# A change to a kernel

A Trainium2 kernel in Tile. Each change is traced through the code before it is run; then its result is given, and at the end why.

## The inputs

From the reference program:

~~~python
kernel_name = 'mk_seq_postln_d1_jaxref_r4_233e1b'
_drawn_inputs = setup_inputs
def setup_inputs(seed: int=0):
    np.random.seed(seed)
    _w = jnp.asarray
    def _L0_attn_setup():
        import jax, jax.numpy as jnp
        import numpy as np
        D_MODEL = 512
        HEADS = 16
        HEAD_DIM = D_MODEL // HEADS
        key = jax.random.key(seed)
        k1, k2, k3 = jax.random.split(key, 3)
        B, S = (1, 512)
        x = jax.random.normal(k1, (B, S, D_MODEL), dtype=jnp.float32)
        Wqkv_w = jax.random.normal(k2, (D_MODEL + 2 * HEAD_DIM, D_MODEL), dtype=jnp.float32) * D_MODEL ** (-0.5)
        Wqkv_b = jnp.zeros((D_MODEL + 2 * HEAD_DIM,), dtype=jnp.float32)
        out_w = jax.random.normal(k3, (D_MODEL, D_MODEL), dtype=jnp.float32) * D_MODEL ** (-0.5)
        out_b = jnp.zeros((D_MODEL,), dtype=jnp.float32)
        return {'x': x, 'Wqkv_w': Wqkv_w, 'Wqkv_b': Wqkv_b, 'out_w': out_w, 'out_b': out_b}
    _L0_attn_in = _L0_attn_setup()
    def _L0_ffn_setup():
        import jax, jax.numpy as jnp
        import numpy as np
        B, S, D, E, FF, TOPK = (4, 512, 512, 8, 128, 2)
        key = jax.random.key(seed)
        k0, k1, k2, k3, k4 = jax.random.split(key, 5)
        x = jax.random.normal(k0, (B, S, D), dtype=jnp.float32)
        router_w = jax.random.normal(k1, (E, D), dtype=jnp.float32) * 0.02
        w1 = jax.random.normal(k2, (E, D, FF), dtype=jnp.float32) * 0.02
        w2 = jax.random.normal(k3, (E, FF, D), dtype=jnp.float32) * 0.02
        w3 = jax.random.normal(k4, (E, D, FF), dtype=jnp.float32) * 0.02
        return {'x': x, 'router_w': router_w, 'w1': w1, 'w2': w2, 'w3': w3}
    _L0_ffn_in = _L0_ffn_setup()
    _d = {'L0_attn_x': _L0_attn_in['x'], 'L0_attn_Wqkv_w': _L0_attn_in['Wqkv_w'], 'L0_attn_Wqkv_b': _L0_attn_in['Wqkv_b'], 'L0_attn_out_w': _L0_attn_in['out_w'], 'L0_attn_out_b': _L0_attn_in['out_b'], 'L0_ffn_router_w': _L0_ffn_in['router_w'], 'L0_ffn_w1': _L0_ffn_in['w1'], 'L0_ffn_w2': _L0_ffn_in['w2'], 'L0_ffn_w3': _L0_ffn_in['w3']}
    _x0 = _d['L0_attn_x']
    _d['L0_attn_x'] = jax.random.normal(jax.random.fold_in(jax.random.key(seed), 1), (2, 2048, 512), dtype=_x0.dtype)
    del _x0
    return _d
def setup_inputs(seed=0):
    import zlib
    import numpy as np
    out = dict(_drawn_inputs(seed))
    spreads = {'L0_attn_Wqkv_b': (0.0, 0.1), 'L0_attn_out_b': (0.0, 0.1)}
    factors = {'L0_ffn_router_w': 3.723, 'L0_ffn_w1': 3.29, 'L0_ffn_w2': 3.215, 'L0_ffn_w3': 3.214}
    for name, (base, spread) in spreads.items():
        noise = np.random.default_rng([zlib.crc32(name.encode()), seed]).standard_normal(out[name].shape)
        drawn = base * np.exp(spread * noise) if base else spread * noise
        out[name] = jnp.asarray(drawn.astype(out[name].dtype))
    for name, factor in factors.items():
        out[name] = (out[name] * factor).astype(out[name].dtype)
    return out
~~~

## The kernel

This version passes the check below.

~~~python
import math
from collections import deque
from contextlib import ExitStack
import concourse.bass as bass
import concourse.tile as tile
from concourse import mybir
from concourse._compat import with_exitstack
from concourse.masks import make_identity
F32 = mybir.dt.float32
BF16 = mybir.dt.bfloat16
U32 = mybir.dt.uint32
I32 = mybir.dt.int32
AF = mybir.ActivationFunctionType
ALU = mybir.AluOpType
AX = mybir.AxisListType
PSUM = bass.MemoryType.PSUM
P = 128
HD = 32
NG = 4
TG = 4
GT = TG * P
MASKED = -1.0e30
EPS = 1e-5
LIMIT = 1.0e20
@with_exitstack
def mqa_postln_moe_postln(
    ctx: ExitStack,
    tc: tile.TileContext,
    x: bass.AP,
    wqkv: bass.AP,
    bqkv: bass.AP,
    wout: bass.AP,
    bout: bass.AP,
    wrouter: bass.AP,
    w1: bass.AP,
    w2: bass.AP,
    w3: bass.AP,
    out: bass.AP,
):
    nc = tc.nc
    B, S, D = x.shape
    E, _, FF = w1.shape
    NHH = D // P
    NDC = D // P
    GPB = S // GT
    NGRP = B * GPB
    NT = NGRP * TG
    TPB = GPB * TG
    EB = 4
    scale = 1.0 / math.sqrt(HD)
    const = ctx.enter_context(tc.tile_pool(name="const", bufs=1))
    wts = ctx.enter_context(tc.tile_pool(name="wts", bufs=1))
    def quad(g):
        return slice(g * HD, (g + 1) * HD)
    def mm(*args, **kwargs):
        return tc.keep_in_program_order(nc.tensor.matmul(*args, **kwargs))
    def tr(*args):
        return tc.keep_in_program_order(nc.tensor.transpose(*args))
    ident = const.tile([P, P], F32, name="ident")
    make_identity(nc, ident)
    ident_b = const.tile([P, P], BF16, name="ident_b")
    nc.vector.tensor_copy(ident_b, ident)
    ones = const.tile([P, HD], F32, name="ones")
    nc.vector.memset(ones, 1.0)
    mask_qk = const.tile([P, NHH, P], BF16, name="mask_qk")
    mask_kq = const.tile([P, NHH, P], BF16, name="mask_kq")
    for m, step, ch in ((mask_qk, -1, 1), (mask_kq, 1, -1)):
        nc.gpsimd.memset(m, 0.0)
        nc.gpsimd.affine_select(
            out=m, in_=m, compare_op=ALU.is_ge, fill=MASKED, base=0,
            pattern=[[0, NHH], [step, P]], channel_multiplier=ch,
        )
    neg = const.tile([P, P], BF16, name="neg")
    nc.vector.memset(neg, 0.0)
    for g in range(NG):
        nc.vector.memset(neg[g * HD : g * HD + 2, :], -1.0)
    shifts = []
    for i in range(2):
        sh = const.tile([P, NHH, NG, HD], BF16, name=f"shift{i}")
        nc.vector.memset(sh, 0.0)
        shifts.append(sh)
    iota_e = const.tile([P, TG, E], F32, name="iota_e")
    nc.gpsimd.iota(
        iota_e, pattern=[[0, TG], [1, E]], base=0, channel_multiplier=0,
        allow_small_or_imprecise_dtypes=True,
    )
    neg_half = const.tile([P, TG], F32, name="neg_half")
    nc.vector.memset(neg_half, -0.5)
    fine = const.tile([P, NT, D // HD], F32, name="fine")
    bq_sb = const.tile([P, NHH], F32, name="bq_sb")
    bkv_sb = const.tile([P, 1], F32, name="bkv_sb")
    bo_sb = const.tile([P, D], F32, name="bo_sb")
    wqT = wts.tile([P, NDC, D], F32, name="wqT")
    wkvT = wts.tile([P, NDC, NG, HD], F32, name="wkvT")
    woT = wts.tile([P, NHH, D], F32, name="woT")
    wrT = wts.tile([P, NDC, E], F32, name="wrT")
    w1_sb = wts.tile([P, NDC, E, FF], BF16, name="w1_sb")
    w3_sb = wts.tile([P, NDC, E, FF], BF16, name="w3_sb")
    w2_sb = wts.tile([P, E, D], BF16, name="w2_sb")
    def run(full):
        es = ExitStack()
        kvp = es.enter_context(tc.tile_pool(name="kv", bufs=GPB + 1))
        grp = es.enter_context(tc.tile_pool(name="grp", bufs=2))
        x1p = es.enter_context(tc.tile_pool(name="x1p", bufs=3))
        att = es.enter_context(tc.tile_pool(name="att", bufs=2))
        ptp = es.enter_context(tc.tile_pool(name="pt", bufs=3))
        ffn = es.enter_context(tc.tile_pool(name="ffn", bufs=2))
        sml = es.enter_context(tc.tile_pool(name="sml", bufs=4))
        psc = es.enter_context(tc.tile_pool(name="psc", bufs=2, space=PSUM))
        psa = es.enter_context(tc.tile_pool(name="psa", bufs=1, space=PSUM))
        psm = es.enter_context(tc.tile_pool(name="psm", bufs=3, space=PSUM))
        def pair():
            return psc.tile([P, 2, NHH, P], F32, tag="sc", name="sc")
        def bank(dtype=F32, shape=(P, 512)):
            return psm.tile(list(shape), dtype, tag="m", name="m")
        def load_x(G):
            b, gi = divmod(G, GPB)
            xt = grp.tile([P, TG, D], F32, tag="x", name="xt")
            nc.sync.dma_start(
                xt, x[b, gi * GT : (gi + 1) * GT, :].rearrange("(t p) d -> p t d", p=P)
            )
            return xt
        def prep_weights():
            wq_n = grp.tile([P, NHH, D], F32, tag="qT", name="wq_n")
            wkv_n = ffn.tile([2 * HD, D], F32, tag="a", name="wkv_n")
            wo_n = grp.tile([P, NHH, D], F32, tag="qT", name="wo_n")
            wr_n = ffn.tile([E, D], F32, tag="a", name="wr_n")
            nc.scalar.dma_start(wkv_n, wqkv[D:, :])
            nc.scalar.dma_start(wq_n, wqkv[:D, :].rearrange("(h p) d -> p h d", p=P))
            with nc.allow_non_contiguous_dma(reason="a few hundred bias elements"):
                nc.scalar.dma_start(bq_sb, bqkv[:D].rearrange("(h p) -> p h", p=P))
                for g in range(NG):
                    lo = D + (HD if g == NG - 1 else 0)
                    nc.scalar.dma_start(
                        bkv_sb[quad(g), :], bqkv[lo : lo + HD].rearrange("(p o) -> p o", o=1)
                    )
            nc.scalar.dma_start(bo_sb, bout.partition_broadcast(P))
            nc.scalar.dma_start(wo_n, wout.rearrange("(h p) d -> p h d", p=P))
            nc.scalar.dma_start(wr_n, wrouter)
            for dc in range(NDC):
                dcs = slice(dc * P, (dc + 1) * P)
                t = bank()
                tr(t[:, : 2 * HD], wkv_n[:, dcs], ident[: 2 * HD, : 2 * HD])
                nc.vector.tensor_copy(
                    wkvT[:, dc, : NG - 1, :],
                    t[:, None, :HD].to_broadcast([P, NG - 1, HD]),
                )
                nc.vector.tensor_copy(wkvT[:, dc, NG - 1, :], t[:, HD : 2 * HD])
            for dst, src in ((wqT, wq_n), (woT, wo_n)):
                for dc in range(NDC):
                    t = bank()
                    for hh in range(NHH):
                        tr(
                            t[:, hh * P : (hh + 1) * P],
                            src[:, hh, dc * P : (dc + 1) * P], ident,
                        )
                    nc.vector.tensor_copy(dst[:, dc, :], t)
            t = bank()
            for dc in range(NDC):
                tr(t[:, dc * E : (dc + 1) * E], wr_n[:, dc * P : (dc + 1) * P], ident[:E, :E])
            nc.vector.tensor_copy(wrT, t[:, : NDC * E].rearrange("p (c e) -> p c e", c=NDC))
        def load_experts():
            for w_sb, w in ((w1_sb, w1), (w3_sb, w3)):
                for dc in range(NDC):
                    nc.gpsimd.dma_start(
                        w_sb[:, dc, :, :],
                        w[:, dc * P : (dc + 1) * P, :].rearrange("e p f -> p e f"),
                    )
            nc.gpsimd.dma_start(w2_sb, w2.rearrange("e p d -> p e d"))
        kT, v, qTs = {}, {}, {}
        def project(G, xt):
            st = {}
            def turn(t):
                if t == 0:
                    st["xT"] = grp.tile([P, NDC, GT], F32, tag="xT", name="xT", bufs=1)
                p_t = bank()
                for dc in range(NDC):
                    tr(p_t[:, dc * P : (dc + 1) * P], xt[:, t, dc * P : (dc + 1) * P], ident)
                nc.scalar.copy(
                    st["xT"][:, :, t * P : (t + 1) * P],
                    p_t.rearrange("p (c k) -> p c k", c=NDC),
                )
                nc.gpsimd.tensor_add(xt[:, t, :], xt[:, t, :], bo_sb)
            def keys():
                kT_g = kvp.tile([P, GT], F32, tag="kT", name="kT_g")
                v_g = kvp.tile([P, TG, HD], F32, tag="v", name="v_g")
                kT[G], v[G] = kT_g, v_g
                p_kv = bank()
                for dc in range(NDC):
                    mm(
                        p_kv, wkvT[:, dc, :, :].rearrange("p g d -> p (g d)"), st["xT"][:, dc, :],
                        start=(dc == 0), stop=(dc == NDC - 1),
                    )
                last = quad(NG - 1)
                vT = grp.tile([P, GT], F32, tag="vT", name="vT", bufs=1)
                nc.scalar.activation(
                    kT_g[: last.start, :], p_kv[: last.start, :], AF.Identity,
                    bias=bkv_sb[: last.start, :],
                )
                nc.scalar.activation(
                    vT[last, :], p_kv[last, :], AF.Identity, bias=bkv_sb[last, :]
                )
                nc.vector.tensor_scalar(
                    kT_g[last, :], p_kv[:HD, :], bkv_sb[:HD, :], None, ALU.add
                )
                st["vT"] = vT
            def values():
                last = quad(NG - 1)
                p_v = bank()
                for t in range(TG):
                    tr(
                        p_v[:, t * HD : (t + 1) * HD], st["vT"][last, t * P : (t + 1) * P],
                        ident[last, last],
                    )
                nc.vector.tensor_copy(
                    v[G], p_v[:, : TG * HD].rearrange("p (t d) -> p t d", t=TG)
                )
            def queries(hh):
                if hh == 0:
                    qTs[G] = grp.tile([P, TG, NHH, P], F32, tag="qT", name="qT")
                p_q = bank()
                for dc in range(NDC):
                    mm(
                        p_q, wqT[:, dc, hh * P : (hh + 1) * P], st["xT"][:, dc, :],
                        start=(dc == 0), stop=(dc == NDC - 1),
                    )
                nc.scalar.activation(
                    qTs[G][:, :, hh, :], p_q.rearrange("p (t k) -> p t k", t=TG),
                    AF.Identity, bias=bq_sb[:, hh : hh + 1],
                )
            items = [(0.5, lambda t=t: turn(t)) for t in range(TG)]
            items += [(3.4, keys)]
            items += [(3.4, lambda hh=hh: queries(hh)) for hh in range(NHH)]
            items += [(0.4, values)]
            return items
        def shift_steps(T):
            G, t = divmod(T, TG)
            b, gi = divmod(G, GPB)
            qT = qTs[G]
            n = 1 + (gi + t if full else 0)
            st = {}
            def first():
                st["pmax"] = att.tile([P, NHH, NG, GPB - 1 + TG], F32, tag="pmax", name="pmax")
            def tile_max(kt, i):
                ps = [pair() for _ in range(2)]
                diag = kt == t
                if diag:
                    for g in range(NG):
                        mm(ps[g // 2][:, g % 2, :, :], ident_b, mask_qk, start=True, stop=False)
                for hh in range(NHH):
                    for g in range(NG):
                        mm(
                            ps[g // 2][:, g % 2, hh, :], qT[quad(g), t, hh, :],
                            kT[G][quad(g), kt * P : (kt + 1) * P],
                            start=not diag, stop=not diag or hh == NHH - 1,
                        )
                for g2 in range(2):
                    nc.vector.tensor_reduce(
                        st["pmax"][:, :, 2 * g2 : 2 * g2 + 2, i].rearrange("p h g -> p g h"),
                        ps[g2], AX.X, ALU.max,
                    )
            def group_max(c, hh, i):
                ps = [pair() for _ in range(2)]
                for g in range(NG):
                    mm(
                        ps[g // 2][:, g % 2, :, :].rearrange("p h k -> p (h k)"),
                        qT[quad(g), t, hh, :], kT[b * GPB + c][quad(g), :],
                        start=True, stop=True,
                    )
                for g2 in range(2):
                    nc.vector.tensor_reduce(
                        st["pmax"][:, hh, 2 * g2 : 2 * g2 + 2, i],
                        ps[g2].rearrange("p g h k -> p g (h k)"), AX.X, ALU.max,
                    )
            def parts():
                mx = sml.tile([P, NHH, NG], F32, tag="mx", name="mx")
                nc.vector.tensor_reduce(mx, st["pmax"][:, :, :, :n], AX.X, ALU.max)
                sh = shifts[T % 2]
                nc.vector.tensor_copy(sh[:, :, :, 0], mx)
                nc.vector.tensor_sub(sh[:, :, :, 1], mx, sh[:, :, :, 0])
            def turned():
                sh = shifts[T % 2]
                p_t = bank(BF16, (P, NHH, P))
                for hh in range(NHH):
                    tr(p_t[:, hh, :], sh[:, hh, :, :].rearrange("p g d -> p (g d)"), ident_b)
                shT = att.tile([P, NHH, P], BF16, tag="shT", name="shT")
                nc.vector.tensor_copy(shT, p_t)
                shTs[T] = shT
            steps = [first, lambda: tile_max(t, 0)]
            if full:
                steps += [lambda kt=kt: tile_max(kt, 1 + kt) for kt in range(t)]
                steps += [
                    lambda c=c, hh=hh: group_max(c, hh, 1 + t + c)
                    for c in range(gi) for hh in range(NHH)
                ]
            return steps + [parts], turned
        shTs = {}
        def moments(y, mv):
            s = sml.tile([P, 6], F32, tag="st", name="st")
            nc.vector.bn_stats(s, y)
            nc.vector.bn_aggr(mv, s)
        def normalize(o, y, mv):
            r = sml.tile([P, 2], F32, tag="r", name="r")
            nc.vector.tensor_scalar(r[:, 1:2], mv[:, 1:2], EPS, None, ALU.add)
            nc.gpsimd.tensor_tensor(r[:, 0:1], r[:, 1:2], neg_half[:, 0:1], ALU.pow)
            nc.vector.tensor_scalar(r[:, 1:2], mv[:, 0:1], r[:, 0:1], -1.0, ALU.mult, ALU.mult)
            nc.scalar.activation(o, y, AF.Identity, bias=r[:, 1:2], scale=r[:, 0:1])
        x1s = {}
        def after(T, acc, c_sb, xt):
            G, t = divmod(T, TG)
            st = {}
            def sums():
                p_l = bank(F32, (P, NHH, P))
                for g in range(NG):
                    mm(p_l[quad(g), :, :], ones, acc[:, g, :, :], start=True, stop=True)
                lT = att.tile([P, D // HD, HD], F32, tag="lT", name="lT", bufs=1)
                nc.vector.transpose(
                    lT.rearrange("p a b -> p (a b)"), p_l.rearrange("p h k -> p (h k)")
                )
                nc.vector.tensor_scalar(fine[:, T, :], lT[:, :, 0], LIMIT, None, ALU.is_le)
                rl = sml.tile([P, D // HD], F32, tag="rl", name="rl")
                nc.vector.reciprocal(rl, lT[:, :, 0])
                nc.vector.tensor_copy(lT, rl[:, :, None].to_broadcast([P, D // HD, HD]))
                rT = att.tile([P, D], F32, tag="rT", name="rT", bufs=1)
                nc.vector.transpose(rT, lT.rearrange("p a b -> p (a b)"))
                ctxT = att.tile([P, NHH, P], F32, tag="ctxT", name="ctxT", bufs=1)
                nc.vector.tensor_mul(ctxT.rearrange("p h k -> p (h k)"), c_sb, rT)
                st["ctxT"] = ctxT
            def project_out():
                p_o = bank()
                for hh in range(NHH):
                    mm(
                        p_o, st["ctxT"][:, hh, :], woT[:, hh, :],
                        start=(hh == 0), stop=(hh == NHH - 1),
                    )
                if t == 0:
                    x1s[G] = x1p.tile([P, TG, D], F32, tag="x1", name="x1")
                y = x1s[G][:, t, :]
                nc.vector.tensor_add(y, p_o, xt[:, t, :])
                mv = sml.tile([P, 2], F32, tag="mv", name="mv")
                moments(y, mv)
                normalize(y, y, mv)
            return [(0.9, sums), (3.4, project_out)]
        def experts(G):
            b, gi = divmod(G, GPB)
            x1 = x1s[G]
            st = {}
            def route(t):
                if t == 0:
                    st["x1b"] = ffn.tile([P, NDC, GT], BF16, tag="x1b", name="x1b", bufs=1)
                    st["top"] = sml.tile([P, TG, 8], F32, tag="top", name="top")
                    st["idx"] = sml.tile([P, TG, 8], U32, tag="idx", name="idx")
                p_t = bank()
                for dc in range(NDC):
                    tr(p_t[:, dc * P : (dc + 1) * P], x1[:, t, dc * P : (dc + 1) * P], ident)
                x1T = ffn.tile([P, NDC, P], F32, tag="x1T", name="x1T")
                nc.scalar.copy(x1T, p_t.rearrange("p (c k) -> p c k", c=NDC))
                nc.gpsimd.tensor_copy(st["x1b"][:, :, t * P : (t + 1) * P], x1T)
                st["x1T", t] = x1T
            def score(t):
                p_r = bank()
                for dc in range(NDC):
                    mm(
                        p_r[:, :E], st["x1T", t][:, dc, :], wrT[:, dc, :],
                        start=(dc == 0), stop=(dc == NDC - 1),
                    )
                sc = sml.tile([P, E], F32, tag="sc", name="sc")
                nc.vector.tensor_copy(sc, p_r[:, :E])
                nc.vector.max(st["top"][:, t, :], sc)
                nc.vector.max_index(st["idx"][:, t, :], st["top"][:, t, :], sc)
                if t == TG - 1:
                    gates()
            def gates():
                top, idx = st["top"], st["idx"]
                w = sml.tile([P, 2, TG], F32, tag="w", name="w")
                den = sml.tile([P, TG], F32, tag="den", name="den")
                nc.vector.tensor_sub(den, top[:, :, 1], top[:, :, 0])
                nc.scalar.activation(w[:, 1, :], den, AF.Exp)
                nc.vector.tensor_scalar(den, w[:, 1, :], 1.0, 2.0, ALU.add, ALU.mult)
                nc.vector.reciprocal(w[:, 0, :], den)
                nc.vector.tensor_mul(w[:, 1, :], w[:, 1, :], w[:, 0, :])
                idf = sml.tile([P, TG, 2], F32, tag="idf", name="idf")
                nc.vector.tensor_copy(idf, idx[:, :, :2])
                gs = []
                for i in range(2):
                    gt = sml.tile([P, TG, E], F32, tag=f"gate{i}", name="gt")
                    nc.vector.tensor_tensor(
                        gt, iota_e, idf[:, :, i : i + 1].to_broadcast([P, TG, E]), ALU.is_equal
                    )
                    nc.vector.tensor_mul(gt, gt, w[:, i, :, None].to_broadcast([P, TG, E]))
                    gs.append(gt)
                nc.vector.tensor_add(gs[0], gs[0], gs[1])
                st["gate"] = gs[0]
            def up(t, j):
                if j == 0:
                    st["h", t] = ffn.tile([P, E, FF], BF16, tag="h", name="h", bufs=1)
                es_ = slice(j * EB, (j + 1) * EB)
                p1, p3 = bank(), bank()
                for p_h, w_sb in ((p1, w1_sb), (p3, w3_sb)):
                    for dc in range(NDC):
                        mm(
                            p_h, st["x1b"][:, dc, t * P : (t + 1) * P],
                            w_sb[:, dc, es_, :].rearrange("p e f -> p (e f)"),
                            start=(dc == 0), stop=(dc == NDC - 1),
                        )
                a = ffn.tile([P, EB, FF], F32, tag="a", name="a")
                af = a.rearrange("p e f -> p (e f)")
                nc.scalar.activation(af, p1, AF.Tanh, scale=0.5)
                nc.vector.scalar_tensor_tensor(af, af, 1.0, p1, ALU.add, ALU.mult)
                nc.gpsimd.tensor_mul(
                    a, a, st["gate"][:, t, es_, None].to_broadcast([P, EB, FF])
                )
                nc.vector.tensor_mul(
                    st["h", t][:, es_, :].rearrange("p e f -> p (e f)"), p3, af
                )
            def turn(t):
                p_t = bank(BF16, (P, E, P))
                for e in range(E):
                    tr(p_t[:, e, :], st["h", t][:, e, :], ident_b)
                hT = ffn.tile([P, E, P], BF16, tag="hT", name="hT")
                nc.scalar.copy(hT, p_t)
                st["hT", t] = hT
            def down(t):
                p_y = bank()
                for e in range(E):
                    mm(p_y, st["hT", t][:, e, :], w2_sb[:, e, :], start=(e == 0), stop=(e == E - 1))
                y = ffn.tile([P, D], F32, tag="y", name="y")
                nc.vector.tensor_add(y, p_y, x1[:, t, :])
                mv = sml.tile([P, 2], F32, tag="mv", name="mv")
                moments(y, mv)
                normalize(y, y, mv)
                s0 = gi * GT + t * P
                nc.sync.dma_start(out[b, s0 : s0 + P, :], y)
            items = []
            for t in range(TG + 1):
                if t < TG:
                    items.append((0.5, lambda t=t: route(t)))
                if t:
                    items.append((0.9, lambda t=t: score(t - 1)))
            for t in range(TG + 1):
                if t < TG:
                    items.append((1.7, lambda t=t: up(t, 0)))
                if t:
                    items.append((0.5, lambda t=t: turn(t - 1)))
                if t < TG:
                    items.append((1.7, lambda t=t: up(t, 1)))
                if t:
                    items.append((1.7, lambda t=t: down(t - 1)))
            return items
        def attend(T, shT, between):
            G, t = divmod(T, TG)
            b, gi = divmod(G, GPB)
            nk = gi * TG + t + 1
            qT = qTs[G]
            cs = psa.tile([P, NHH, P], F32, tag="cs", name="cs")
            st = {"acc": None}
            def scores(kt):
                Gk, tk = b * GPB + kt // TG, kt % TG
                diag = kt == nk - 1
                pT = ptp.tile([P, NG, NHH, P], F32, tag="pT", name="pT")
                ps = [pair() for _ in range(2)]
                if diag:
                    for g in range(NG):
                        mm(ps[g // 2][:, g % 2, :, :], ident_b, mask_kq, start=True, stop=False)
                for g in range(NG):
                    mm(
                        ps[g // 2][:, g % 2, :, :], kT[Gk][quad(g), tk * P : (tk + 1) * P],
                        qT[quad(g), t, :, :], start=not diag, stop=False,
                    )
                for g in range(NG):
                    mm(
                        ps[g // 2][:, g % 2, :, :], neg[quad(g), :], shT[quad(g), :, :],
                        start=False, stop=True,
                    )
                for g2 in range(2):
                    nc.scalar.activation(
                        pT[:, 2 * g2 : 2 * g2 + 2, :, :], ps[g2], AF.Exp, scale=scale
                    )
                if kt == 0:
                    st["acc"] = pT
                else:
                    first = st["acc"]
                    if kt == 1:
                        st["acc"] = att.tile([P, NG, NHH, P], F32, tag="acc", name="acc")
                    nc.vector.tensor_add(st["acc"], first, pT)
                return pT
            def weigh(kt, pT):
                Gk, tk = b * GPB + kt // TG, kt % TG
                for g in range(NG):
                    mm(
                        cs[quad(g), :, :], v[Gk][:, tk, :], pT[:, g, :, :],
                        start=(kt == 0), stop=(kt == nk - 1),
                    )
            last = None
            for kt in range(nk):
                pT = scores(kt)
                between(kt, nk)
                if last is not None:
                    weigh(kt - 1, last)
                last = pT
            weigh(nk - 1, last)
            c_sb = att.tile([P, D], F32, tag="c_sb", name="c_sb", bufs=1)
            nc.scalar.copy(c_sb, cs.rearrange("p h k -> p (h k)"))
            return st["acc"], c_sb
        queue = []
        count = [0]
        unit = [0]
        def put(due, items, wait=0, step=0):
            for us, f in items:
                queue.append((due, count[0], unit[0] + wait, us, f))
                wait += step
                count[0] += 1
            queue.sort(key=lambda q: q[:2])
        def take(any_=True):
            i = 0
            if not any_:
                ready = [i for i, q in enumerate(queue) if q[2] <= unit[0]]
                if not ready:
                    return None
                i = ready[0]
            _, _, _, us, f = queue.pop(i)
            f()
            return us
        units_left = sum(T % TPB + 1 for T in range(NT))
        work_left = NT * (0.9 + 3.4 + 0.5 + 0.9 + 3.4 + 0.5 + 1.7) + (NGRP - 1) * (
            0.5 * TG + 3.4 * (1 + NHH) + 0.4
        )
        xts = {0: load_x(0)}
        if not full:
            prep_weights()
            load_experts()
        for _, f in project(0, xts[0]):
            f()
        steps, turned = shift_steps(0)
        for s in steps:
            s()
        turned()
        debt = 0.0
        for T in range(NT):
            G, t = divmod(T, TG)
            if t == 0 and G + 1 < NGRP:
                xts[G + 1] = load_x(G + 1)
                put((G + 1) * TG - 1, project(G + 1, xts[G + 1]))
            while queue and queue[0][0] <= T:
                work_left -= take()
            more = T + 1 < NT
            steps, turned = shift_steps(T + 1) if more else ([], None)
            done = [0]
            def between(kt, nk):
                nonlocal debt, units_left, work_left
                upto = (kt + 1) * len(steps) // nk
                for s in steps[done[0] : upto]:
                    s()
                done[0] = upto
                debt += work_left / max(units_left, 1)
                units_left -= 1
                unit[0] += 1
                while queue and debt > 0:
                    us = take(False)
                    if us is None:
                        break
                    debt -= us
                    work_left -= us
                debt = min(debt, 4.0)
                if kt == nk - 1 and turned is not None:
                    turned()
            acc, c_sb = attend(T, shTs[T], between)
            put(T + 2, after(T, acc, c_sb, xts[G]), wait=2, step=1)
            if t == TG - 1:
                while queue and queue[0][0] <= T + 2:
                    work_left -= take()
                put(T + 9, experts(G))
        while queue:
            take()
        es.close()
    run(False)
    with tc.tile_pool(name="chk", bufs=1) as chk, tc.tile_pool(
        name="pck", bufs=1, space=PSUM
    ) as pck:
        worst = chk.tile([P, 1], F32, name="worst")
        nc.vector.tensor_reduce(worst, fine, AX.XY, ALU.min)
        p_w = pck.tile([1, P], F32, name="p_w")
        tr(p_w, worst, ident)
        low = chk.tile([1, 1], F32, name="low")
        nc.vector.tensor_reduce(low, p_w, AX.X, ALU.min)
        bad = chk.tile([1, 1], I32, name="bad")
        nc.vector.tensor_scalar(bad, low, -1.0, 1.0, ALU.mult, ALU.add)
        flag = nc.values_load(bad, min_val=0, max_val=1, skip_runtime_bounds_check_because="it is 1 less a flag that is 0 or 1")
    with tc.If(flag):
        run(True)
_INS = [
    'L0_attn_x', 'L0_attn_Wqkv_w', 'L0_attn_Wqkv_b', 'L0_attn_out_w', 'L0_attn_out_b',
    'L0_ffn_router_w', 'L0_ffn_w1', 'L0_ffn_w2', 'L0_ffn_w3',
]
def kernel(**inputs):
    import numpy as _np
    import concourse.bacc as _bacc
    import concourse.tile as _tile
    from concourse import mybir as _mybir
    from concourse.bass_utils import run_bass_kernel_spmd as _run
    nc = _bacc.Bacc("TRN2", target_bir_lowering=False, num_devices=1)
    arrays, args = {}, []
    for name in _INS:
        a = _np.ascontiguousarray(inputs[name])
        arrays[f"in_{name}_dram"] = a
        args.append(
            nc.dram_tensor(
                f"in_{name}_dram", a.shape, _mybir.dt.from_np(a.dtype), kind="ExternalInput"
            ).ap()
        )
    shape = tuple(inputs['L0_attn_x'].shape)
    args.append(nc.dram_tensor("out_0_dram", shape, F32, kind="ExternalOutput").ap())
    with _tile.TileContext(nc) as tc:
        mqa_postln_moe_postln(tc, *args)
    r = _run(nc, [arrays], core_ids=[0])
    return r.results[0]["out_0_dram"]
~~~

## The check

Each version is built for the chip and then run in the instruction-level simulator with its race detector on. The run must end, and the outputs must be finite and agree with the reference within bounds. A version can fail by a data race, a semaphore race, a deadlock, NaN or inf, wrong values, a read of memory that it has not written, or a refusal by the build. The simulator fills memory that was never written with NaN and refuses most reads of bytes that still belong to an earlier tile. Tile gives a tile its slot at its first write; tiles of one tag take their slots in the order in which the code first writes them, while other ready work may be reordered; a deadlock over slots is found when the kernel is built.

## Change 1, to the kernel above

~~~diff
--- before.py
+++ after.py
@@ -540,7 +540,7 @@
             G, t = divmod(T, TG)
             if t == 0 and G + 1 < NGRP:
                 xts[G + 1] = load_x(G + 1)
-                put((G + 1) * TG - 1, project(G + 1, xts[G + 1]))
+                put((G + 1) * TG - 1, project(G + 1, xts[G + 1]), wait=6)
             while queue and queue[0][0] <= T:
                 work_left -= take()
             more = T + 1 < NT
@@ -567,9 +567,7 @@
             acc, c_sb = attend(T, shTs[T], between)
             put(T + 2, after(T, acc, c_sb, xts[G]), wait=2, step=1)
             if t == TG - 1:
-                while queue and queue[0][0] <= T + 2:
-                    work_left -= take()
-                put(T + 9, experts(G))
+                put(T + 9, experts(G), wait=5)
         while queue:
             take()
         es.close()
~~~

### Trace

1. Hunk 1: `put((G + 1) * TG - 1, project(G + 1, xts[G + 1]), wait=6)` makes the ten projection items eligible only six units later. It touches tags x, xT, qT, kT, v, vT and m. Hunk 2 removes the forced drain of items due by T+2 at each group's end and gives `experts(G)` wait=5. It touches, among others, tags x, x1, acc, c_sb and m.

2. Projection deadline. The items are due at 4G+3, and `while queue and queue[0][0] <= T` ignores the wait. At T=3, `shift_steps(4)` needs `qTs[1]` and `kT[1]`. At T=0 the items are put at unit 0. Tiles 0, 1 and 2 run 1+2+3 units, so they open at unit 6, and the drain at the start of T=3 flushes whatever remains before `shift_steps(T + 1)`. The same holds at T=12 (project 4) and T=16 (project 5, due 19). The last group puts nothing. No KeyError arises.

3. Does `x1 = x1s[G]` exist when `experts(G)` is built at T=4G+3? It is set by `project_out` of tile 4G, due 4G+2, which the drain at 4G+2 forces. For G=0 that is T=2, built at T=3. Present.

4. Could `route(3)` read `x1[:, 3, :]` before `project_out` of T=4G+3 writes it? Both are put at unit U. `sums` opens at U+2, `project_out` at U+3, experts at U+5. Due T+2 sorts before T+9, and both forms of `take` choose the earliest eligible entry. From U+5 on the after items are eligible and stand first; a forced take pops index 0, again the after items. For T=31, `after` is due 33 and `experts(7)` 40, so the final loop keeps the order. Wait 5 exceeds the largest after wait of 3.

5. Tag x has two slots. At T=4G, `load_x(G + 1)` now precedes in code the last reader of xt(G-1), `nc.vector.tensor_add(y, p_o, xt[:, t, :])` of tile 4G-1, previously drained. At T=4: xt(0) and xt(1) hold the slots, xt(2) wants xt(0)'s, and `after(3)` is queued with due 5. The DMA must wait for that read. A cycle needs something that the read has to wait for to depend on the new load.

6. TensorE order is fixed by `keep_in_program_order`. The new load's first consumers on TensorE are the `turn` transposes, opening at U+6 with due 4G+3. `after(4G-1)` opens at U+2 and U+3 with due 4G+1, so it always comes out first, on an eligible take or a forced one. `project_out` needs `woT`, ctxT and x1 slots, none fed by xt(G+1). The load waits, the read runs, the load follows: no cycle. Its release wait also orders the overwrite behind the read.

7. Does a first write placed before an old tile's last read work at all? Tag h has bufs=1, and `up(t, 0)` writes h(t) before `turn(t-1)` reads h(t-1). There the blocked write holds p3 while the transpose takes another of three m banks. The load in step 6 holds no bank, so it is the easier case.

8. c_sb has one slot. Tightest point: T=15 is followed by T=16 with one unit. `after(15)` opens at U+2, but T=16 reaches only U+1, so `nc.scalar.copy(c_sb, ...)` for tile 16 is written before `sums(15)`. It waits while cs(16) stays held. At T=17 the drain (due 17) emits `sums(15)` and `project_out(15)` before any `weigh` of 17, so TensorE reaches them without needing cs. c_sb(15) is released, then cs(16).

9. acc has two slots: tiles 14 and 15 hold them; 16 uses its pT as accumulator. Tile 17 writes acc at kt=1, after `sums(15)`. pT(16) plus two pT of tile 17 make three, and `sums(16)` is due 18, before tile 18 writes one.

10. x1 has three slots. x1(G) is first written in `project_out(4G)`, emitted after the drain at T=4G. `experts(G-3)` is due 4G, so it is flushed by then: `experts(4)` at 28, before x1(7). The new wait cannot delay it past its due.

11. kT and v have five slots: group 5 replaces group 0 during batch 1, after its last use. For qT, group G+1 replaces G-1, whose last `attend` is over. Debt changes only when, and so in which order, the queued items are taken; no shape, operand or byte total changes. In `run(True)` the same queue rules hold, with longer `steps`.

12. The riskiest new access is the load of xt(G+1) ahead of the last read of xt(G-1). The queue's sort by due plus waits 3 against 6 close it. Numerics are unchanged, so the forecast is a pass, with a small remaining risk of a slot deadlock.

Verdict before the run: it passes the check (chance of passing: 88 in 100).

### Result

The version passed the check. It also gave the right result on a Trainium2 chip.

## Why change 1 passed

A near version deadlocked:

~~~text
DeadlockException: Deadlock detected!
Tile xt_852 (needed by I-853, InstDMACopy from kernel.py::119) is waiting for a slot of tag 'x' of pool 'grp' (bufs=2); all of that tag's slots are held by xt_135, xt_337.
If the tiles on a line above must be live at the same time, raise bufs= for their tag or give some of them another tag.
  line 611, in kernel: with _tile.TileContext(nc) as tc:
~~~

From that version to this one:

~~~diff
--- before.py
+++ after.py
@@ -541,5 +541,5 @@
             if t == 0 and G + 1 < NGRP:
                 xts[G + 1] = load_x(G + 1)
-                put((G + 1) * TG - 1, project(G + 1, xts[G + 1]))
+                put((G + 1) * TG - 1, project(G + 1, xts[G + 1]), wait=6)
             while queue and queue[0][0] <= T:
                 work_left -= take()
~~~

The easiest break is the two-slot tag x. With the group-end drain gone, `load_x(G + 1)` at T=4 is written while `after(3)`, due 5, is still queued. Its `project_out` holds the last read of xt(0): `nc.vector.tensor_add(y, p_o, xt[:, t, :])`. The load of xt(2) must wait for that read.

TensorE order is fixed by `keep_in_program_order`. The unit count is 1+2+3+4 = 10 at the end of T=3, so `sums` opens at 12 and `project_out` at 13. With `wait=6` the `turn` transposes of `project(2)` open at 16. Their due of 7 also sorts behind 5, so both precede them.

In the near version `project(2)` had no wait and was eligible from unit 10. At unit 11 `take(False)` could pick `turn` while `after(3)` was closed. Its transposes, reading xt(2), then stood before the `project_out` matmuls. Load waits for xt(0)'s read, that read for the matmuls, the matmuls for the transposes, the transposes for the load. The message names the tag and holders: xt_852 waits, xt_135 and xt_337 hold x. They are likely groups 2, 0 and 1. The order rule comes from the code, the slot wait from the message.

The trace in hindsight. Step 6 decided it: `after(4G-1)` opens at U+2 and U+3 against U+6, with due 4G+1 against 4G+3. The numbers recount correctly, and step 5 names the very pair of tiles at T=4.

Step 4 is false where it says "both forms of `take` choose the earliest eligible entry". The forced `take()` keeps i = 0 and pops the first entry whatever its unit; the same step says so later, and its conclusion stands on the due order together with the waits, 5 against 3.

The pass settles the remaining slot-deadlock doubt of step 12 for this build, the c_sb, acc and x1 cases of steps 8 to 10 included. `run(True)` was built as well; no printed line shows that it was executed.

To carry over. When a forced drain before a reload is removed, compare the opening unit and due of the old tile's last reader with those of the new tile's first consumer, if both pass through one engine kept in program order.
